# A change to a kernel

A Trainium2 kernel in Tile for eight cores. Each change is traced through the code before it is run; then its result is given, and at the end why.

## The inputs

From the reference program:

~~~python
kernel_name = 'mk_early_fusion_d1_tok_img1024_r4_c20d71'
~~~

The reference program's inputs, by name, type and shape, before any split over the cores:

~~~text
x: bfloat16 [64, 3, 112, 112]
txt: bfloat16 [64, 32, 256]
L0_tok_W1: bfloat16 [768, 256]
L0_tok_b1: bfloat16 [256]
L0_tok_W2: bfloat16 [256, 256]
L0_tok_b2: bfloat16 [256]
L0_attn_w_attn: bfloat16 [768, 256]
L0_attn_w_proj: bfloat16 [256, 256]
L0_ffn_ln1_w: bfloat16 [256]
L0_ffn_ln1_b: bfloat16 [256]
L0_ffn_ln2_w: bfloat16 [256]
L0_ffn_ln2_b: bfloat16 [256]
L0_ffn_attn_gate_w: bfloat16 [256, 8]
L0_ffn_q_w: bfloat16 [8, 256, 128]
L0_ffn_q_b: bfloat16 [8, 128]
L0_ffn_k_w: bfloat16 [256, 128]
L0_ffn_k_b: bfloat16 [128]
L0_ffn_v_w: bfloat16 [256, 128]
L0_ffn_v_b: bfloat16 [128]
L0_ffn_o_w: bfloat16 [8, 128, 256]
L0_ffn_o_b: bfloat16 [8, 256]
L0_ffn_rel_table: bfloat16 [129, 128]
L0_ffn_ff_gate_w: bfloat16 [256, 16]
L0_ffn_ff_w1: bfloat16 [16, 256, 128]
L0_ffn_ff_b1: bfloat16 [16, 128]
L0_ffn_ff_w2: bfloat16 [16, 128, 256]
L0_ffn_ff_b2: bfloat16 [16, 256]
~~~

## The kernel

This version passes the check below.

~~~python
import math
import concourse.bass as bass
import concourse.tile as tile
from concourse import mybir
from concourse.masks import make_identity
BF = mybir.dt.bfloat16
F32 = mybir.dt.float32
AF = mybir.ActivationFunctionType
ALU = mybir.AluOpType
AX = mybir.AxisListType
NI = 8
T = 81
NT = NI * T
D = 256
P = 108
NTILE = NT // P
EPS = 1e-5
SHIFT = 80.0
def input_shard_spec():
    return {
        "x": (("core_a", "core_b", "hbm"), None, None, None),
        "txt": (("core_a", "core_b", "hbm"), None, None),
    }
def kernel(tc: tile.TileContext, ins: dict, outs: list) -> None:
    nc = tc.nc
    out = outs[0]
    W = {k: v for k, v in ins.items()}
    with (
        tc.tile_pool(name="const", bufs=1) as cp,
        tc.tile_pool(name="work", bufs=2) as wp,
        tc.tile_pool(name="ps2", bufs=2, space=bass.MemoryType.PSUM) as pp2,
        tc.tile_pool(name="ps1", bufs=4, space=bass.MemoryType.PSUM) as pp1,
    ):
        ecm = tc.tile_pool(name="early", bufs=1)
        ep = ecm.__enter__()
        def ps_pair(dt=F32):
            return pp2.tile([128, 2, 512], F32, name="pair")
        def ps_one(shape, dt=F32):
            return pp1.tile(shape, dt, name="one")
        xs = ep.tile([56, 3, 16, 112], BF, name="xs")
        xap = ins["x"][:, :, :, :].rearrange("b c (gh py) w -> b gh c (py w)", py=16)
        for c in range(3):
            nc.sync.dma_start(
                out=xs[:, c].rearrange("p a w -> p (a w)"),
                in_=xap[:, :, c, :],
            )
        w1 = ep.tile([128, 6, D], BF, name="w1")
        nc.scalar.dma_start(out=w1[:], in_=W["L0_tok_W1"][:, :].rearrange("(kc p) d -> p kc d", p=128))
        wa = ep.tile([128, 6, D], BF, name="wa")
        nc.scalar.dma_start(out=wa[:], in_=W["L0_attn_w_attn"][:, :].rearrange("(oc p) c -> p oc c", p=128))
        wpn = ep.tile([128, 2, D], BF, name="wpn")
        nc.scalar.dma_start(out=wpn[:], in_=W["L0_attn_w_proj"][:, :].rearrange("(oc p) c -> p oc c", p=128))
        vrow = ep.tile([38, 128], BF, name="vrow")
        nc.vector.memset(vrow[:], 0.0)
        o = 0
        VOFF = {}
        for nm, n in (("L0_tok_b1", 2), ("L0_ffn_ln1_w", 2), ("L0_ffn_ln1_b", 2), ("L0_ffn_ln2_w", 2),
                      ("L0_ffn_ln2_b", 2), ("L0_ffn_q_b", 8), ("L0_ffn_k_b", 1), ("L0_ffn_v_b", 1), ("L0_ffn_ff_b1", 16)):
            a = W[nm]
            src = a[:, :] if len(a.shape) == 2 else a[:].rearrange("(n p) -> n p", p=128)
            nc.gpsimd.dma_start(out=vrow[o:o + n, :], in_=src)
            VOFF[nm] = o
            o += n
        w2 = ep.tile([128, 2, D], BF, name="w2")
        nc.sync.dma_start(out=w2[:], in_=W["L0_tok_W2"][:, :].rearrange("(kc p) d -> p kc d", p=128))
        base = ep.tile([P, NTILE, D], BF, name="base")
        b2 = W["L0_tok_b2"]
        nc.sync.dma_start(
            out=base[:].rearrange("p j d -> p (j d)").rearrange("p (j d) -> p j d", d=D),
            in_=b2[:].rearrange("(o j d) -> o j d", o=1, j=1).to_broadcast([P, NTILE, D]),
        )
        for i in range(NI):
            t0, t1 = i * T + 49, (i + 1) * T
            while t0 < t1:
                j = t0 // P
                te = min(t1, (j + 1) * P)
                s = t0 - (i * T + 49)
                nc.sync.dma_start(out=base[t0 - j * P:te - j * P, j, :], in_=ins["txt"][i, s:s + te - t0, :])
                t0 = te
        qw = cp.tile([128, 8, 2, 128], BF, name="qw")
        for c in range(2):
            nc.sync.dma_start(out=qw[:, :, c, :], in_=W["L0_ffn_q_w"][:, :, :].rearrange("e (c p) h -> c p e h", p=128)[c])
        kw = cp.tile([128, 2, 128], BF, name="kw")
        nc.sync.dma_start(out=kw[:], in_=W["L0_ffn_k_w"][:, :].rearrange("(c p) h -> p c h", p=128))
        vw = cp.tile([128, 2, 128], BF, name="vw")
        nc.sync.dma_start(out=vw[:], in_=W["L0_ffn_v_w"][:, :].rearrange("(c p) h -> p c h", p=128))
        agw = cp.tile([128, 2, 8], BF, name="agw")
        nc.sync.dma_start(out=agw[:], in_=W["L0_ffn_attn_gate_w"][:, :].rearrange("(c p) h -> p c h", p=128))
        fgw = cp.tile([128, 2, 16], BF, name="fgw")
        nc.sync.dma_start(out=fgw[:], in_=W["L0_ffn_ff_gate_w"][:, :].rearrange("(c p) h -> p c h", p=128))
        rt = cp.tile([128, 2, 128], BF, name="rt")
        nc.sync.dma_start(out=rt[:, 0, :], in_=W["L0_ffn_rel_table"][0:128, :])
        nc.sync.dma_start(out=rt[0:1, 1, :], in_=W["L0_ffn_rel_table"][128:129, :])
        ow = cp.tile([128, 8, D], BF, name="ow")
        nc.sync.dma_start(out=ow[:], in_=W["L0_ffn_o_w"][:, :, :].rearrange("e h d -> h e d"))
        ob = cp.tile([8, D], BF, name="ob")
        nc.sync.dma_start(out=ob[:], in_=W["L0_ffn_o_b"][:, :])
        fb2 = cp.tile([16, D], BF, name="fb2")
        nc.sync.dma_start(out=fb2[:], in_=W["L0_ffn_ff_b2"][:, :])
        fw1 = cp.tile([128, 16, 2, 128], BF, name="fw1")
        for c in range(2):
            nc.sync.dma_start(out=fw1[:, :, c, :], in_=W["L0_ffn_ff_w1"][:, :, :].rearrange("e (c p) h -> c p e h", p=128)[c])
        fw2 = cp.tile([128, 16, D], BF, name="fw2")
        nc.sync.dma_start(out=fw2[:], in_=W["L0_ffn_ff_w2"][:, :, :].rearrange("e h d -> h e d"))
        ident = cp.tile([128, 128], BF, name="ident")
        make_identity(nc, ident[:])
        eps_t = cp.tile([128, 1], F32, name="eps_t")
        nc.vector.memset(eps_t[:], EPS)
        shift_t = cp.tile([128, 1], F32, name="shift_t")
        nc.vector.memset(shift_t[:], -SHIFT)
        ones = cp.tile([128, 1], BF, name="ones")
        nc.vector.memset(ones[:], 1.0)
        pm = cp.tile([128, 2], F32, name="pm")
        pmf = ep.tile([128, 2, 4, 32], BF, name="pmf")
        nc.gpsimd.memset(pmf[:], 0.0)
        for par in range(2):
            nc.gpsimd.tensor_copy(
                pmf[:, par, :, par * 16:par * 16 + 16],
                ident[:].rearrange("p (b r) -> p b r", r=32)[:, :, par * 16:par * 16 + 16],
            )
        nc.vector.reduce_sum(pm[:], pmf[:].rearrange("p a b r -> p a (b r)"), axis=AX.X)
        nc.vector.tensor_scalar_mul(pm[:], pm[:], 0.25)
        E = cp.tile([T, 16, T], BF, name="E")
        dk = ep.tile([T, T], F32, name="dk")
        nc.gpsimd.iota(dk[:], pattern=[[-1, T]], base=0, channel_multiplier=1, allow_small_or_imprecise_dtypes=True)
        dkm = ep.tile([T, T], F32, name="dkm")
        nc.gpsimd.tensor_scalar_min(dkm[:], dk[:], 0.0)
        c01 = ep.tile([T, T], BF, name="c01")
        nc.gpsimd.memset(c01[:], 1.0)
        nc.gpsimd.affine_select(out=c01[:], in_=c01[:], pattern=[[1, T]], compare_op=ALU.is_ge, fill=0.0, base=0, channel_multiplier=-1)
        HORD = []
        for r in range(4):
            for m in range(2):
                for par in range(2):
                    HORD.append(8 * m + 2 * r + par)
        for idx, h in enumerate(HORD):
            slope = 2.0 ** (-0.5 * (h + 1))
            nc.scalar.activation(E[:, idx, :], dkm[:], AF.Exp, scale=slope)
        nc.gpsimd.tensor_tensor(E[:], E[:], c01[:].rearrange("k (o q) -> k o q", o=1).to_broadcast([T, 16, T]), ALU.mult)
        sel = cp.tile([16, 16, 128], BF, name="sel")
        nc.gpsimd.tensor_copy(sel[:], ident[:16, :16].rearrange("p (e o) -> p e o", o=1).to_broadcast([16, 16, 128]))
        vT = cp.tile([128, 38], F32, name="vT")
        tp = ps_one([128, 38], BF)
        nc.tensor.transpose(tp[:], vrow[:], ident[:38, :38])
        nc.vector.tensor_copy(vT[:], tp[:])
        def vec(nm, i=0):
            return vT[:, VOFF[nm] + i:VOFF[nm] + i + 1]
        waT = cp.tile([128, 2, 768], BF, name="waT")
        for c in range(2):
            tp = ps_one([128, 768], BF)
            for oc in range(6):
                nc.tensor.transpose(tp[:, oc * 128:(oc + 1) * 128], wa[:, oc, c * 128:(c + 1) * 128], ident[:])
            nc.vector.tensor_copy(waT[:, c, :], tp[:])
        wpT = cp.tile([128, 2, D], BF, name="wpT")
        tp = ps_one([128, 2, D], BF)
        for c in range(2):
            for oc in range(2):
                nc.tensor.transpose(tp[:, c, oc * 128:(oc + 1) * 128], wpn[:, oc, c * 128:(c + 1) * 128], ident[:])
        nc.vector.tensor_copy(wpT[:], tp[:])
        SC = 128.0 ** -0.5
        R = cp.tile([128, 161 + 47], BF, name="R")
        rbe = cp.tile([128, 2], F32, name="rbe")
        tp = ps_one([128, 2, 128], BF)
        nc.tensor.transpose(tp[:, 0, :], rt[:, 0, :], ident[:])
        nc.tensor.transpose(tp[:, 1, 0:1], rt[0:1, 1, :], ident[0:1, 0:1])
        nc.vector.tensor_scalar_mul(rbe[:, 0:1], tp[:, 0, 0:1], SC)
        nc.vector.tensor_scalar_mul(rbe[:, 1:2], tp[:, 1, 0:1], SC)
        nc.vector.tensor_scalar_mul(R[:, 16:144], tp[:, 0, :], SC)
        nc.vector.tensor_copy(R[:, 0:16], rbe[:, 0:1].to_broadcast([128, 16]))
        nc.vector.tensor_copy(R[:, 144:208], rbe[:, 1:2].to_broadcast([128, 64]))
        vbd = ep.tile([128, 8, 8], BF, name="vbd")
        nc.vector.memset(vbd[:], 0.0)
        nc.vector.tensor_copy(vbd[:].rearrange("p a b -> p (a b)")[:, 0:64:9], vec("L0_ffn_v_b").to_broadcast([128, 8]))
        b1d = ep.tile([128, 16, 16], BF, name="b1d")
        nc.vector.memset(b1d[:], 0.0)
        o1 = VOFF["L0_ffn_ff_b1"]
        nc.vector.tensor_copy(b1d[:].rearrange("p a b -> p (a b)")[:, 0:256:17], vT[:, o1:o1 + 16])
        nb1 = cp.tile([128, 16], F32, name="nb1")
        nc.vector.tensor_scalar_mul(nb1[:], vT[:, o1:o1 + 16], -1.0)
        Cm = cp.tile([8, D], BF, name="Cm")
        C2 = cp.tile([16, D], BF, name="C2")
        def build_consts():
            ps = ps_one([8, D])
            for e in range(8):
                nc.tensor.matmul(ps[:], vbd[:, e, :], ow[:, e, :], start=(e == 0), stop=(e == 7))
            nc.vector.tensor_tensor(Cm[:], ps[:], ob[:], ALU.add)
            ps = ps_one([16, D])
            for e in range(16):
                nc.tensor.matmul(ps[:], b1d[:, e, :], fw2[:, e, :], start=(e == 0), stop=(e == 15))
            nc.vector.tensor_tensor(C2[:], ps[:], fb2[:], ALU.add)
        pT = ep.tile([128, 6, 392], BF, name="pT")
        xr = ep.tile([56, 3, 7, 16, 16], BF, name="xr")
        for c in range(3):
            nc.vector.tensor_copy(xr[:, c], xs[:, c].rearrange("p py (gw px) -> p gw py px", gw=7))
            tp = ps_one([128, 2, 392], BF)
            for hf in range(2):
                for gw in range(7):
                    nc.tensor.transpose(
                        tp[:, hf, gw * 56:(gw + 1) * 56],
                        xr[:, c, gw, hf * 8:(hf + 1) * 8, :].rearrange("p a b -> p (a b)"),
                        ident[:56, :56],
                    )
            if c == 1:
                nc.scalar.copy(pT[:, 2 * c:2 * c + 2, :], tp[:])
            else:
                nc.vector.tensor_copy(pT[:, 2 * c:2 * c + 2, :], tp[:])
        sT = ep.tile([128, 2, NI, T], BF, name="sT")
        nc.gpsimd.memset(sT[:], 0.0)
        for dh in range(2):
            ps = ps_one([128, 392])
            for kc in range(6):
                nc.tensor.matmul(ps[:], w1[:, kc, dh * 128:(dh + 1) * 128], pT[:, kc, :], start=(kc == 0), stop=(kc == 5))
            for b in range(0, NI, 4):
                nc.scalar.activation(
                    sT[:, dh, b:b + 4, 0:49].rearrange("p b (gh gw) -> p b gh gw", gw=7),
                    ps[:].rearrange("p (gw b gh) -> p b gh gw", gw=7, b=8)[:, b:b + 4],
                    AF.Silu, bias=vec("L0_tok_b1", dh),
                )
        sTf = sT[:].rearrange("p c b t -> p c (b t)")
        h = cp.tile([P, NTILE, D], F32, name="h")
        xT = cp.tile([128, 2, NT], BF, name="xT")
        Qm = cp.tile([128, 2, 2, NT], BF, name="Qm")
        kT = cp.tile([128, 2, NT], BF, name="kT")
        Vx = cp.tile([T, NI, 16, 17], BF, name="Vx")
        nc.gpsimd.memset(Vx[:, :, :, 16:17], 1.0)
        yT = cp.tile([128, 2, NT], BF, name="yT")
        src = cp.tile([P, NTILE, D], F32, name="src")
        x1T = cp.tile([128, 2, NT], BF, name="x1T")
        qT = cp.tile([128, 8, NT], BF, name="qT")
        k2T = cp.tile([128, NT + 47], BF, name="k2T")
        nc.gpsimd.memset(k2T[:, NT:], 0.0)
        V2 = cp.tile([T, NI, 128], BF, name="V2")
        ctT = cp.tile([128, 8, NT], BF, name="ctT")
        gT = cp.tile([8, NT], BF, name="gT")
        x2 = cp.tile([P, NTILE, D], F32, name="x2")
        hx = cp.tile([P, NTILE, D], F32, name="hx")
        x2T = cp.tile([128, 2, NT], BF, name="x2T")
        g2T = cp.tile([16, NT], BF, name="g2T")
        fin = cp.tile([P, NTILE, D], BF, name="fin")
        def stats(srct, ha, nm):
            mv = wp.tile([P, 3, 2], F32, name="mv" + nm)
            for jj in range(3):
                st = wp.tile([P, 6], F32, name="st" + nm)
                nc.vector.bn_stats(st[:], srct[:, ha * 3 + jj, :])
                nc.vector.bn_aggr(mv[:, jj, :], st[:])
            return mv
        def rsqrt(dst, var, nm):
            ln = wp.tile([P, 3], F32, name="ln" + nm)
            nc.scalar.activation(ln[:], var, AF.Ln, bias=eps_t[:P, :])
            nc.scalar.activation(dst, ln[:], AF.Exp, scale=-0.5)
        def to_T(srct, ha, mv, rs, dstT, w=None, b=None, nm=""):
            tp = ps_one([128, 2, 324], BF)
            for jj in range(3):
                xb = wp.tile([P, D], BF, name="xb")
                nc.vector.tensor_scalar(xb[:], srct[:, ha * 3 + jj, :], mv[:, jj, 0:1], rs[:, jj:jj + 1], ALU.subtract, ALU.mult)
                for c in range(2):
                    nc.tensor.transpose(tp[:, c, jj * P:(jj + 1) * P], xb[:, c * 128:(c + 1) * 128], ident[:P, :P])
            sl = slice(ha * 324, (ha + 1) * 324)
            if w is None:
                nc.vector.tensor_copy(dstT[:, :, sl], tp[:])
            else:
                nc.vector.tensor_scalar(dstT[:, 0, sl], tp[:, 0, :], vec(w, 0), vec(b, 0), ALU.mult, ALU.add)
                nc.scalar.activation(dstT[:, 1, sl], tp[:, 1, :], AF.Identity, bias=vec(b, 1), scale=vec(w, 1))
        def tok_out(ha):
            for jj in range(3):
                j = ha * 3 + jj
                ps = ps_one([P, D])
                for c in range(2):
                    nc.tensor.matmul(ps[:], sTf[:, c, j * P:(j + 1) * P], w2[:, c, :], start=(c == 0), stop=(c == 1))
                nc.vector.tensor_tensor(h[:, j, :], ps[:], base[:, j, :], ALU.add)
        def attn_qkv(ha):
            mv = stats(h, ha, "a")
            rs = wp.tile([P, 3], F32, name="rsa")
            rsqrt(rs[:], mv[:, :, 1], "a")
            to_T(h, ha, mv, rs, xT)
            sl = slice(ha * 324, (ha + 1) * 324)
            for m in range(2):
                ps = ps_one([128, 324])
                for c in range(2):
                    nc.tensor.matmul(ps[:], waT[:, c, m * 128:(m + 1) * 128], xT[:, c, sl], start=(c == 0), stop=(c == 1))
                nc.scalar.activation(Qm[:, m, 0, sl], ps[:], AF.Copy, scale=pm[:, 0:1])
                nc.vector.tensor_scalar_mul(Qm[:, m, 1, sl], ps[:], pm[:, 1:2])
                ps = ps_one([128, 324])
                for c in range(2):
                    nc.tensor.matmul(ps[:], waT[:, c, 256 + m * 128:256 + (m + 1) * 128], xT[:, c, sl], start=(c == 0), stop=(c == 1))
                nc.vector.tensor_copy(kT[:, m, sl], ps[:])
            for i2 in range(2):
                ps = ps_one([128, 2, D])
                i0 = ha * 4 + i2 * 2
                for ii in range(2):
                    for c in range(2):
                        nc.tensor.matmul(ps[:T, ii, :], xT[:, c, (i0 + ii) * T:(i0 + ii + 1) * T], waT[:, c, 512:768], start=(c == 0), stop=(c == 1))
                nc.scalar.copy(Vx[:, i0:i0 + 2, :, 0:16], ps[:T].rearrange("p i (hh d) -> p i hh d", d=16))
        def attn_core(ha):
            tp = ps_one([128, 2, 4, 82], BF)
            for ii in range(4):
                i = ha * 4 + ii
                s0 = i * T
                PT = wp.tile([T, 16 * T + 47], BF, name="PT", bufs=3)
                nc.gpsimd.memset(PT[:, 16 * T:], 0.0)
                for rp in range(2):
                    S = ps_pair()
                    for r2 in range(2):
                        r = rp * 2 + r2
                        for m in range(2):
                            nc.tensor.matmul(
                                S[:T, r2, m * 162:(m + 1) * 162],
                                kT[32 * r:32 * r + 32, m, s0:s0 + T],
                                Qm[32 * r:32 * r + 32, m, :, s0:s0 + T],
                                start=True, stop=True,
                            )
                    nc.scalar.activation(
                        PT[:, rp * 648:(rp + 1) * 648].rearrange("p (a b) -> p a b", a=2),
                        S[:T, :, 0:324], AF.Exp)
                nc.vector.tensor_tensor(PT[:, 0:1296], PT[:, 0:1296], E[:].rearrange("p a q -> p (a q)"), ALU.mult)
                yps = ps_one([128, 16, 17])
                for idx, hd in enumerate(HORD):
                    nc.tensor.matmul(yps[:, hd, :], PT[:, idx * T:idx * T + 128], Vx[:, i, hd, :], start=True, stop=True)
                rc = wp.tile([T, 16], F32, name="rc")
                nc.vector.reciprocal(rc[:], yps[:T, :, 16])
                yb = wp.tile([T, 16, 16], BF, name="yb")
                nc.vector.tensor_tensor(yb[:], yps[:T, :, 0:16], rc[:].rearrange("p (a o) -> p a o", o=1).to_broadcast([T, 16, 16]), ALU.mult)
                ybf = yb[:].rearrange("p a b -> p (a b)")
                for c in range(2):
                    nc.tensor.transpose(tp[:, c, ii, 0:T], ybf[:, c * 128:(c + 1) * 128], ident[:T, :T])
            sl = slice(ha * 324, (ha + 1) * 324)
            nc.scalar.copy(yT[:, :, sl].rearrange("p c (i t) -> p c i t", t=T), tp[:, :, :, 0:T])
            for jj in range(3):
                j = ha * 3 + jj
                ps = ps_one([P, D])
                for c in range(2):
                    nc.tensor.matmul(ps[:], yT[:, c, j * P:(j + 1) * P], wpT[:, c, :], start=(c == 0), stop=(c == 1))
                nc.vector.tensor_tensor(h[:, j, :], ps[:], h[:, j, :], ALU.add)
        def topk_gates(lg, n, a, E_, G, nm):
            l = wp.tile([n, a, E_], F32, name="l" + nm)
            nc.vector.tensor_copy(l[:], lg)
            m8 = wp.tile([n, a, 8], F32, name="m8" + nm)
            for k in range(a):
                nc.vector.max(out=m8[:, k, :], in_=l[:, k, :])
            d = wp.tile([n, a, E_], F32, name="d" + nm)
            nc.vector.tensor_tensor(d[:], l[:], m8[:, :, 0:1].to_broadcast([n, a, E_]), ALU.subtract)
            nc.scalar.activation(d[:], d[:], AF.Exp)
            mk = wp.tile([n, a, E_], F32, name="mk" + nm)
            nc.vector.tensor_tensor(mk[:], l[:], m8[:, :, 1:2].to_broadcast([n, a, E_]), ALU.is_ge)
            nc.vector.tensor_tensor(mk[:], mk[:], d[:], ALU.mult)
            s = wp.tile([n, a], F32, name="s" + nm)
            nc.vector.reduce_sum(s[:], mk[:], axis=AX.X)
            nc.vector.reciprocal(s[:], s[:])
            nc.vector.tensor_tensor(G, mk[:], s[:].rearrange("p (a o) -> p a o", o=1).to_broadcast([n, a, E_]), ALU.mult)
        def moa_qkv(ha):
            mv = stats(h, ha, "b")
            r1 = wp.tile([P, 3], F32, name="r1")
            rsqrt(r1[:], mv[:, :, 1], "b1")
            v2 = wp.tile([P, 3], F32, name="v2")
            nc.vector.tensor_tensor(v2[:], r1[:], r1[:], ALU.mult)
            nc.vector.tensor_tensor(v2[:], v2[:], mv[:, :, 1], ALU.mult)
            r2 = wp.tile([P, 3], F32, name="r2")
            rsqrt(r2[:], v2[:], "b2")
            nc.vector.tensor_tensor(r2[:], r2[:], r1[:], ALU.mult)
            to_T(h, ha, mv, r2, x1T, "L0_ffn_ln1_w", "L0_ffn_ln1_b")
            for jj in range(3):
                j = ha * 3 + jj
                nc.gpsimd.tensor_scalar(src[:, j, :], h[:, j, :], mv[:, jj, 0:1], r1[:, jj:jj + 1], ALU.subtract, ALU.mult)
            sl = slice(ha * 324, (ha + 1) * 324)
            lg = ps_one([128, 4, 8])
            for ii in range(4):
                i = ha * 4 + ii
                for c in range(2):
                    nc.tensor.matmul(lg[:T, ii, :], x1T[:, c, i * T:(i + 1) * T], agw[:, c, :], start=(c == 0), stop=(c == 1))
            G = wp.tile([T, 4, 8], F32, name="G")
            topk_gates(lg[:T], T, 4, 8, G[:], "g1")
            Gb = wp.tile([T, 4, 8], BF, name="Gb")
            nc.vector.tensor_copy(Gb[:], G[:])
            ps = ps_one([128, 324])
            for c in range(2):
                nc.tensor.matmul(ps[:], kw[:, c, :], x1T[:, c, sl], start=(c == 0), stop=(c == 1))
            km = wp.tile([128, 4], F32, name="km")
            nc.vector.reduce_sum(km[:], ps[:].rearrange("p (i t) -> p i t", t=T), axis=AX.X)
            nc.vector.tensor_scalar_mul(km[:], km[:], -1.0 / T)
            for ii in range(4):
                nc.vector.tensor_scalar(k2T[:, (ha * 4 + ii) * T:(ha * 4 + ii + 1) * T], ps[:, ii * T:(ii + 1) * T],
                                        km[:, ii:ii + 1], SC, ALU.add, ALU.mult)
            ps = ps_one([128, 4, 128])
            for ii in range(4):
                i = ha * 4 + ii
                for c in range(2):
                    nc.tensor.matmul(ps[:T, ii, :], x1T[:, c, i * T:(i + 1) * T], vw[:, c, :], start=(c == 0), stop=(c == 1))
            nc.scalar.copy(V2[:, ha * 4:ha * 4 + 4, :], ps[:T])
            for e in range(8):
                ps = ps_one([128, 324])
                for c in range(2):
                    nc.tensor.matmul(ps[:], qw[:, e, c, :], x1T[:, c, sl], start=(c == 0), stop=(c == 1))
                if e % 2 == 0:
                    nc.scalar.activation(qT[:, e, sl], ps[:], AF.Identity, bias=vec("L0_ffn_q_b", e))
                else:
                    nc.vector.tensor_scalar_add(qT[:, e, sl], ps[:], vec("L0_ffn_q_b", e))
            gtp = ps_one([8, 4, 82], BF)
            for ii in range(4):
                nc.tensor.transpose(gtp[:, ii, 0:T], Gb[:, ii, :], ident[:T, :T])
            nc.vector.tensor_copy(gT[:, sl].rearrange("p (i t) -> p i t", t=T), gtp[:, :, 0:T])
            return G
        QB = [(0, 14), (14, 14), (28, 14), (42, 13), (55, 13), (68, 13)]
        def moa_core(ha, G):
            PT2 = wp.tile([T, 32 * T + 47], BF, name="PT2")
            nc.gpsimd.memset(PT2[:, 32 * T:], 0.0)
            qv = qT[:].rearrange("p e (i t) -> p e i t", t=T)
            for q0, nb in QB:
                S = ps_one([128, 512])
                Sv = S[:, 0:32 * nb].rearrange("p (i e q) -> p i e q", i=4, e=8)
                for ii in range(4):
                    i = ha * 4 + ii
                    nc.tensor.matmul(Sv[:, ii], k2T[:, i * T:i * T + 128], qv[:, :, i, q0:q0 + nb],
                                     start=(ii == 0), stop=False, skip_group_check=True)
                for q in range(nb):
                    st = 80 - (q0 + q)
                    nc.tensor.matmul(Sv[:, :, :, q], R[:, st:st + 128],
                                     qv[:, :, ha * 4:ha * 4 + 4, q0 + q].rearrange("p e i -> p i e"),
                                     start=False, stop=(q == nb - 1), skip_group_check=True)
                nc.scalar.activation(
                    PT2[:, 0:32 * T].rearrange("p (g q) -> p g q", q=T)[:, :, q0:q0 + nb],
                    S[:T, 0:32 * nb].rearrange("p (g q) -> p g q", q=nb), AF.Exp, bias=shift_t[:T, :])
            sm = ps_one([128, 32])
            for j in range(32):
                nc.tensor.matmul(sm[:, j:j + 1], PT2[:, j * T:j * T + 128], ones[:T, :], start=True, stop=True)
            f = wp.tile([T, 32], F32, name="f")
            nc.vector.reciprocal(f[:], sm[:T, :])
            fbf = wp.tile([T, 32], BF, name="fbf")
            nc.vector.tensor_tensor(fbf[:], f[:], G[:].rearrange("p a e -> p (a e)"), ALU.mult)
            for ii in range(4):
                i = ha * 4 + ii
                fb = ps_pair()
                cx = ps_pair()
                fbs = wp.tile([128, 2, 324], BF, name="fbs")
                for e in range(8):
                    nc.tensor.matmul(fb[:, e // 4, (e % 4) * T:(e % 4 + 1) * T], fbf[:, ii * 8 + e:ii * 8 + e + 1].to_broadcast([T, 128]),
                                     ident[:T, :T], start=True, stop=True)
                for g in range(2):
                    nc.tensor.matmul(cx[:, g, 0:324], V2[:, i, :], PT2[:, (ii * 8 + g * 4) * T:(ii * 8 + g * 4 + 4) * T], start=True, stop=True)
                nc.scalar.copy(fbs[:], fb[:, :, 0:324])
                nc.vector.tensor_tensor(
                    ctT[:, :, i * T:(i + 1) * T].rearrange("p (a e) q -> p a e q", a=2),
                    cx[:, :, 0:324].rearrange("p a (e q) -> p a e q", e=4), fbs[:].rearrange("p a (e q) -> p a e q", e=4), ALU.mult)
            for jj in range(3):
                j = ha * 3 + jj
                ps = ps_one([P, D])
                tsl = slice(j * P, (j + 1) * P)
                nc.tensor.matmul(ps[:], gT[:, tsl], Cm[:], start=True, stop=False)
                for e in range(8):
                    nc.tensor.matmul(ps[:], ctT[:, e, tsl], ow[:, e, :], start=False, stop=(e == 7))
                nc.vector.tensor_tensor(x2[:, j, :], ps[:], src[:, j, :], ALU.add)
                nc.gpsimd.tensor_tensor(hx[:, j, :], x2[:, j, :], h[:, j, :], ALU.add)
        def moe(ha):
            mv = stats(x2, ha, "c")
            rs = wp.tile([P, 3], F32, name="rsc")
            rsqrt(rs[:], mv[:, :, 1], "c")
            to_T(x2, ha, mv, rs, x2T, "L0_ffn_ln2_w", "L0_ffn_ln2_b")
            sl = slice(ha * 324, (ha + 1) * 324)
            lg = ps_one([P, 3, 16])
            for jj in range(3):
                j = ha * 3 + jj
                for c in range(2):
                    nc.tensor.matmul(lg[:, jj, :], x2T[:, c, j * P:(j + 1) * P], fgw[:, c, :], start=(c == 0), stop=(c == 1))
            G2 = wp.tile([P, 3, 16], BF, name="G2")
            topk_gates(lg[:], P, 3, 16, G2[:], "g2")
            gtp = ps_one([16, 324], BF)
            for jj in range(3):
                nc.tensor.transpose(gtp[:, jj * P:(jj + 1) * P], G2[:, jj, :], ident[:P, :P])
            nc.vector.tensor_copy(g2T[:, sl], gtp[:])
            acc = [ps_pair(), ps_pair()]
            def av(jj):
                return acc[jj // 2][:P, jj % 2, 0:D]
            for jj in range(3):
                nc.tensor.matmul(av(jj), g2T[:, ha * 324 + jj * P:ha * 324 + (jj + 1) * P], C2[:], start=True, stop=False)
            for e in range(16):
                gb = ps_one([128, 324])
                nc.tensor.matmul(gb[:], sel[:, e, :], g2T[:, sl], start=True, stop=True)
                gbs = wp.tile([128, 324], BF, name="gbs")
                nc.scalar.copy(gbs[:], gb[:])
                ps = ps_one([128, 324])
                for c in range(2):
                    nc.tensor.matmul(ps[:], fw1[:, e, c, :], x2T[:, c, sl], start=(c == 0), stop=(c == 1))
                hT = wp.tile([128, 324], BF, name="hT", bufs=3)
                nc.vector.scalar_tensor_tensor(hT[:], ps[:], nb1[:, e:e + 1], gbs[:], ALU.max, ALU.mult)
                for jj in range(3):
                    nc.tensor.matmul(av(jj), hT[:, jj * P:(jj + 1) * P], fw2[:, e, :], start=False, stop=(e == 15))
            for jj in range(3):
                j = ha * 3 + jj
                nc.vector.tensor_tensor(fin[:, j, :], av(jj), hx[:, j, :], ALU.add)
        for ha in range(2):
            tok_out(ha)
        for ha in range(2):
            attn_qkv(ha)
        build_consts()
        ecm.__exit__(None, None, None)
        lcm = tc.tile_pool(name="late", bufs=1, reuse_waits="tile")
        lp = lcm.__enter__()
        every = lp.tile([P, 8, NTILE, D], BF, name="every")
        for ha in range(2):
            attn_core(ha)
        Gs = [moa_qkv(ha) for ha in range(2)]
        for ha in range(2):
            moa_core(ha, Gs[ha])
        for ha in range(2):
            moe(ha)
        with tc.collective(replica_groups=[list(range(8))], shared_outs=[every[:]], sems=1) as cc:
            (recv,) = cc.sems
            cc.remote_dma_broadcast_einops(
                every[:].rearrange("p r a f -> p r (a f)"), fin[:].rearrange("p a f -> p (a f)"),
                remote_sem=recv, repeat="R p f -> S p R f")
            cc.wait_inc(recv, 16, acquire=[every[:]])
        ov = out[:, :, :].rearrange("b t d -> (b t) d").rearrange("(r j p) d -> p r j d", r=8, p=P)
        nc.sync.dma_start(out=ov, in_=every[:])
        lcm.__exit__(None, None, None)
~~~

## The check

Each version is built for the chip and then run in the instruction-level simulator with its race detector on. The run must end, and the outputs must be finite and agree with the reference within bounds. A version can fail by a data race, a semaphore race, a deadlock, NaN or inf, wrong values, a read of memory that it has not written, or a refusal by the build. The simulator fills memory that was never written with NaN and refuses most reads of bytes that still belong to an earlier tile. Tile gives a tile its slot at its first write; tiles of one tag take their slots in the order in which the code first writes them, while other ready work may be reordered; a deadlock over slots is found when the kernel is built.

## Change 1, to the kernel above

~~~diff
--- before.py
+++ after.py
@@ -16,6 +16,8 @@
 NTILE = NT // P
 EPS = 1e-5
 SHIFT = 80.0
+ACT_E = (1, 3, 5, 7, 9, 11, 13, 15)
+GRP = (((0, 3),), ((0, 2), (2, 1)))
 def input_shard_spec():
     return {
         "x": (("core_a", "core_b", "hbm"), None, None, None),
@@ -37,73 +39,60 @@
             return pp2.tile([128, 2, 512], F32, name="pair")
         def ps_one(shape, dt=F32):
             return pp1.tile(shape, dt, name="one")
+        ident = cp.tile([128, 128], BF, name="ident")
+        make_identity(nc, ident[:])
         xs = ep.tile([56, 3, 16, 112], BF, name="xs")
         xap = ins["x"][:, :, :, :].rearrange("b c (gh py) w -> b gh c (py w)", py=16)
         for c in range(3):
-            nc.sync.dma_start(
-                out=xs[:, c].rearrange("p a w -> p (a w)"),
-                in_=xap[:, :, c, :],
-            )
+            nc.sync.dma_start(out=xs[:, c].rearrange("p a w -> p (a w)"), in_=xap[:, :, c, :])
         w1 = ep.tile([128, 6, D], BF, name="w1")
         nc.scalar.dma_start(out=w1[:], in_=W["L0_tok_W1"][:, :].rearrange("(kc p) d -> p kc d", p=128))
-        wa = ep.tile([128, 6, D], BF, name="wa")
-        nc.scalar.dma_start(out=wa[:], in_=W["L0_attn_w_attn"][:, :].rearrange("(oc p) c -> p oc c", p=128))
-        wpn = ep.tile([128, 2, D], BF, name="wpn")
-        nc.scalar.dma_start(out=wpn[:], in_=W["L0_attn_w_proj"][:, :].rearrange("(oc p) c -> p oc c", p=128))
         vrow = ep.tile([38, 128], BF, name="vrow")
-        nc.vector.memset(vrow[:], 0.0)
         o = 0
         VOFF = {}
         for nm, n in (("L0_tok_b1", 2), ("L0_ffn_ln1_w", 2), ("L0_ffn_ln1_b", 2), ("L0_ffn_ln2_w", 2),
                       ("L0_ffn_ln2_b", 2), ("L0_ffn_q_b", 8), ("L0_ffn_k_b", 1), ("L0_ffn_v_b", 1), ("L0_ffn_ff_b1", 16)):
+            VOFF[nm] = (o, n)
+            o += n
+        def load_vec(eng, nm):
+            o, n = VOFF[nm]
             a = W[nm]
-            src = a[:, :] if len(a.shape) == 2 else a[:].rearrange("(n p) -> n p", p=128)
-            nc.gpsimd.dma_start(out=vrow[o:o + n, :], in_=src)
-            VOFF[nm] = o
-            o += n
+            eng.dma_start(out=vrow[o:o + n, :], in_=a[:, :] if len(a.shape) == 2 else a[:].rearrange("(n p) -> n p", p=128))
         w2 = ep.tile([128, 2, D], BF, name="w2")
-        nc.sync.dma_start(out=w2[:], in_=W["L0_tok_W2"][:, :].rearrange("(kc p) d -> p kc d", p=128))
-        base = ep.tile([P, NTILE, D], BF, name="base")
-        b2 = W["L0_tok_b2"]
-        nc.sync.dma_start(
-            out=base[:].rearrange("p j d -> p (j d)").rearrange("p (j d) -> p j d", d=D),
-            in_=b2[:].rearrange("(o j d) -> o j d", o=1, j=1).to_broadcast([P, NTILE, D]),
-        )
-        for i in range(NI):
-            t0, t1 = i * T + 49, (i + 1) * T
-            while t0 < t1:
-                j = t0 // P
-                te = min(t1, (j + 1) * P)
-                s = t0 - (i * T + 49)
-                nc.sync.dma_start(out=base[t0 - j * P:te - j * P, j, :], in_=ins["txt"][i, s:s + te - t0, :])
-                t0 = te
+        nc.scalar.dma_start(out=w2[:], in_=W["L0_tok_W2"][:, :].rearrange("(kc p) d -> p kc d", p=128))
+        txt = ep.tile([128, 2, D], BF, name="txt")
+        nc.sync.dma_start(out=txt[:], in_=ins["txt"][:, :, :].rearrange("(a b) t d -> (b t) a d", a=2))
+        b2 = ep.tile([1, D], BF, name="b2")
+        nc.scalar.dma_start(out=b2[:], in_=W["L0_tok_b2"][:].rearrange("(o d) -> o d", o=1))
+        wa = ep.tile([128, 6, D], BF, name="wa")
+        nc.sync.dma_start(out=wa[:], in_=W["L0_attn_w_attn"][:, :].rearrange("(oc p) c -> p oc c", p=128))
+        wpn = ep.tile([128, 2, D], BF, name="wpn")
+        nc.sync.dma_start(out=wpn[:], in_=W["L0_attn_w_proj"][:, :].rearrange("(oc p) c -> p oc c", p=128))
+        for nm in VOFF:
+            load_vec(nc.gpsimd, nm)
+        rt = ep.tile([128, 2, 128], BF, name="rt")
+        nc.scalar.dma_start(out=rt[:, 0, :], in_=W["L0_ffn_rel_table"][0:128, :])
+        nc.scalar.dma_start(out=rt[0:1, 1, :], in_=W["L0_ffn_rel_table"][128:129, :])
         qw = cp.tile([128, 8, 2, 128], BF, name="qw")
-        for c in range(2):
-            nc.sync.dma_start(out=qw[:, :, c, :], in_=W["L0_ffn_q_w"][:, :, :].rearrange("e (c p) h -> c p e h", p=128)[c])
+        nc.sync.dma_start(out=qw[:].rearrange("p e c h -> p (e c) h"), in_=W["L0_ffn_q_w"][:, :, :].rearrange("e (c p) h -> p (e c) h", p=128))
         kw = cp.tile([128, 2, 128], BF, name="kw")
-        nc.sync.dma_start(out=kw[:], in_=W["L0_ffn_k_w"][:, :].rearrange("(c p) h -> p c h", p=128))
+        nc.scalar.dma_start(out=kw[:], in_=W["L0_ffn_k_w"][:, :].rearrange("(c p) h -> p c h", p=128))
         vw = cp.tile([128, 2, 128], BF, name="vw")
-        nc.sync.dma_start(out=vw[:], in_=W["L0_ffn_v_w"][:, :].rearrange("(c p) h -> p c h", p=128))
+        nc.scalar.dma_start(out=vw[:], in_=W["L0_ffn_v_w"][:, :].rearrange("(c p) h -> p c h", p=128))
         agw = cp.tile([128, 2, 8], BF, name="agw")
         nc.sync.dma_start(out=agw[:], in_=W["L0_ffn_attn_gate_w"][:, :].rearrange("(c p) h -> p c h", p=128))
         fgw = cp.tile([128, 2, 16], BF, name="fgw")
         nc.sync.dma_start(out=fgw[:], in_=W["L0_ffn_ff_gate_w"][:, :].rearrange("(c p) h -> p c h", p=128))
-        rt = cp.tile([128, 2, 128], BF, name="rt")
-        nc.sync.dma_start(out=rt[:, 0, :], in_=W["L0_ffn_rel_table"][0:128, :])
-        nc.sync.dma_start(out=rt[0:1, 1, :], in_=W["L0_ffn_rel_table"][128:129, :])
         ow = cp.tile([128, 8, D], BF, name="ow")
         nc.sync.dma_start(out=ow[:], in_=W["L0_ffn_o_w"][:, :, :].rearrange("e h d -> h e d"))
         ob = cp.tile([8, D], BF, name="ob")
         nc.sync.dma_start(out=ob[:], in_=W["L0_ffn_o_b"][:, :])
         fb2 = cp.tile([16, D], BF, name="fb2")
         nc.sync.dma_start(out=fb2[:], in_=W["L0_ffn_ff_b2"][:, :])
-        fw1 = cp.tile([128, 16, 2, 128], BF, name="fw1")
-        for c in range(2):
-            nc.sync.dma_start(out=fw1[:, :, c, :], in_=W["L0_ffn_ff_w1"][:, :, :].rearrange("e (c p) h -> c p e h", p=128)[c])
         fw2 = cp.tile([128, 16, D], BF, name="fw2")
         nc.sync.dma_start(out=fw2[:], in_=W["L0_ffn_ff_w2"][:, :, :].rearrange("e h d -> h e d"))
-        ident = cp.tile([128, 128], BF, name="ident")
-        make_identity(nc, ident[:])
+        fw1 = cp.tile([128, 16, 2, 128], BF, name="fw1")
+        nc.sync.dma_start(out=fw1[:].rearrange("p e c h -> p (e c) h"), in_=W["L0_ffn_ff_w1"][:, :, :].rearrange("e (c p) h -> p (e c) h", p=128))
         eps_t = cp.tile([128, 1], F32, name="eps_t")
         nc.vector.memset(eps_t[:], EPS)
         shift_t = cp.tile([128, 1], F32, name="shift_t")
@@ -111,15 +100,18 @@
         ones = cp.tile([128, 1], BF, name="ones")
         nc.vector.memset(ones[:], 1.0)
         pm = cp.tile([128, 2], F32, name="pm")
-        pmf = ep.tile([128, 2, 4, 32], BF, name="pmf")
-        nc.gpsimd.memset(pmf[:], 0.0)
-        for par in range(2):
-            nc.gpsimd.tensor_copy(
-                pmf[:, par, :, par * 16:par * 16 + 16],
-                ident[:].rearrange("p (b r) -> p b r", r=32)[:, :, par * 16:par * 16 + 16],
-            )
-        nc.vector.reduce_sum(pm[:], pmf[:].rearrange("p a b r -> p a (b r)"), axis=AX.X)
+        nc.vector.reduce_sum(
+            pm[:].rearrange("p (a o) -> p a o", o=1),
+            ident[:].rearrange("p (b a r) -> p a b r", a=2, r=16), axis=AX.XY)
+        Sel = ep.tile([128, 4 * T], BF, name="Sel")
+        nc.vector.memset(Sel[:], 0.0)
+        for i in range(4):
+            nc.vector.tensor_copy(Sel[32 * i:32 * i + 32, i * T + 49:(i + 1) * T], ident[32 * i:32 * i + 32, 32 * i:32 * i + 32])
+        imask = ep.tile([1, 4, T], BF, name="imask")
+        nc.vector.memset(imask[:], 1.0)
+        nc.vector.memset(imask[:, :, 49:], 0.0)
         nc.vector.tensor_scalar_mul(pm[:], pm[:], 0.25)
+        nc.scalar.preload_act_table_set("natural_log_exp_and_others")
         E = cp.tile([T, 16, T], BF, name="E")
         dk = ep.tile([T, T], F32, name="dk")
         nc.gpsimd.iota(dk[:], pattern=[[-1, T]], base=0, channel_multiplier=1, allow_small_or_imprecise_dtypes=True)
@@ -137,14 +129,46 @@
             slope = 2.0 ** (-0.5 * (h + 1))
             nc.scalar.activation(E[:, idx, :], dkm[:], AF.Exp, scale=slope)
         nc.gpsimd.tensor_tensor(E[:], E[:], c01[:].rearrange("k (o q) -> k o q", o=1).to_broadcast([T, 16, T]), ALU.mult)
-        sel = cp.tile([16, 16, 128], BF, name="sel")
-        nc.gpsimd.tensor_copy(sel[:], ident[:16, :16].rearrange("p (e o) -> p e o", o=1).to_broadcast([16, 16, 128]))
+        pT = ep.tile([128, 6, 392], BF, name="pT")
+        xr = ep.tile([56, 3, 7, 16, 16], BF, name="xr")
+        for c in range(3):
+            xv = xs[:, c].rearrange("p py (gw px) -> p gw py px", gw=7)
+            if c == 1:
+                nc.scalar.copy(xr[:, c], xv)
+            else:
+                nc.vector.tensor_copy(xr[:, c], xv)
+            tp = ps_one([128, 2, 392], BF)
+            for hf in range(2):
+                for gw in range(7):
+                    nc.tensor.transpose(
+                        tp[:, hf, gw * 56:(gw + 1) * 56],
+                        xr[:, c, gw, hf * 8:(hf + 1) * 8, :].rearrange("p a b -> p (a b)"),
+                        ident[:56, :56],
+                    )
+            if c == 1:
+                nc.scalar.copy(pT[:, 2 * c:2 * c + 2, :], tp[:])
+            else:
+                nc.vector.tensor_copy(pT[:, 2 * c:2 * c + 2, :], tp[:])
         vT = cp.tile([128, 38], F32, name="vT")
         tp = ps_one([128, 38], BF)
         nc.tensor.transpose(tp[:], vrow[:], ident[:38, :38])
         nc.vector.tensor_copy(vT[:], tp[:])
         def vec(nm, i=0):
-            return vT[:, VOFF[nm] + i:VOFF[nm] + i + 1]
+            return vT[:, VOFF[nm][0] + i:VOFF[nm][0] + i + 1]
+        sT = ep.tile([128, 2, NI, T], BF, name="sT")
+        nc.gpsimd.memset(sT[:, :, :, 49:], 0.0)
+        nc.scalar.preload_act_table_set("silu_and_others")
+        for dh in range(2):
+            ps = ps_one([128, 392])
+            for kc in range(6):
+                nc.tensor.matmul(ps[:], w1[:, kc, dh * 128:(dh + 1) * 128], pT[:, kc, :], start=(kc == 0), stop=(kc == 5))
+            for b in range(0, NI, 4):
+                nc.scalar.activation(
+                    sT[:, dh, b:b + 4, 0:49].rearrange("p b (gh gw) -> p b gh gw", gw=7),
+                    ps[:].rearrange("p (gw b gh) -> p b gh gw", gw=7, b=8)[:, b:b + 4],
+                    AF.Silu, bias=vec("L0_tok_b1", dh),
+                )
+        nc.scalar.preload_act_table_set("natural_log_exp_and_others")
         waT = cp.tile([128, 2, 768], BF, name="waT")
         for c in range(2):
             tp = ps_one([128, 768], BF)
@@ -173,8 +197,10 @@
         nc.vector.tensor_copy(vbd[:].rearrange("p a b -> p (a b)")[:, 0:64:9], vec("L0_ffn_v_b").to_broadcast([128, 8]))
         b1d = ep.tile([128, 16, 16], BF, name="b1d")
         nc.vector.memset(b1d[:], 0.0)
-        o1 = VOFF["L0_ffn_ff_b1"]
-        nc.vector.tensor_copy(b1d[:].rearrange("p a b -> p (a b)")[:, 0:256:17], vT[:, o1:o1 + 16])
+        o1 = VOFF["L0_ffn_ff_b1"][0]
+        for e in range(16):
+            if e not in ACT_E:
+                nc.vector.tensor_copy(b1d[:, e, e:e + 1], vT[:, o1 + e:o1 + e + 1])
         nb1 = cp.tile([128, 16], F32, name="nb1")
         nc.vector.tensor_scalar_mul(nb1[:], vT[:, o1:o1 + 16], -1.0)
         Cm = cp.tile([8, D], BF, name="Cm")
@@ -188,34 +214,6 @@
             for e in range(16):
                 nc.tensor.matmul(ps[:], b1d[:, e, :], fw2[:, e, :], start=(e == 0), stop=(e == 15))
             nc.vector.tensor_tensor(C2[:], ps[:], fb2[:], ALU.add)
-        pT = ep.tile([128, 6, 392], BF, name="pT")
-        xr = ep.tile([56, 3, 7, 16, 16], BF, name="xr")
-        for c in range(3):
-            nc.vector.tensor_copy(xr[:, c], xs[:, c].rearrange("p py (gw px) -> p gw py px", gw=7))
-            tp = ps_one([128, 2, 392], BF)
-            for hf in range(2):
-                for gw in range(7):
-                    nc.tensor.transpose(
-                        tp[:, hf, gw * 56:(gw + 1) * 56],
-                        xr[:, c, gw, hf * 8:(hf + 1) * 8, :].rearrange("p a b -> p (a b)"),
-                        ident[:56, :56],
-                    )
-            if c == 1:
-                nc.scalar.copy(pT[:, 2 * c:2 * c + 2, :], tp[:])
-            else:
-                nc.vector.tensor_copy(pT[:, 2 * c:2 * c + 2, :], tp[:])
-        sT = ep.tile([128, 2, NI, T], BF, name="sT")
-        nc.gpsimd.memset(sT[:], 0.0)
-        for dh in range(2):
-            ps = ps_one([128, 392])
-            for kc in range(6):
-                nc.tensor.matmul(ps[:], w1[:, kc, dh * 128:(dh + 1) * 128], pT[:, kc, :], start=(kc == 0), stop=(kc == 5))
-            for b in range(0, NI, 4):
-                nc.scalar.activation(
-                    sT[:, dh, b:b + 4, 0:49].rearrange("p b (gh gw) -> p b gh gw", gw=7),
-                    ps[:].rearrange("p (gw b gh) -> p b gh gw", gw=7, b=8)[:, b:b + 4],
-                    AF.Silu, bias=vec("L0_tok_b1", dh),
-                )
         sTf = sT[:].rearrange("p c b t -> p c (b t)")
         h = cp.tile([P, NTILE, D], F32, name="h")
         xT = cp.tile([128, 2, NT], BF, name="xT")
@@ -265,9 +263,12 @@
             for jj in range(3):
                 j = ha * 3 + jj
                 ps = ps_one([P, D])
-                for c in range(2):
-                    nc.tensor.matmul(ps[:], sTf[:, c, j * P:(j + 1) * P], w2[:, c, :], start=(c == 0), stop=(c == 1))
-                nc.vector.tensor_tensor(h[:, j, :], ps[:], base[:, j, :], ALU.add)
+                tl = slice(jj * P, (jj + 1) * P)
+                nc.tensor.matmul(ps[:], Sel[:, tl], txt[:, ha, :], start=True, stop=False)
+                nc.tensor.matmul(ps[:], imask[:].rearrange("o i t -> o (i t)")[:, tl], b2[:], start=False, stop=False)
+                for c in range(2):
+                    nc.tensor.matmul(ps[:], sTf[:, c, j * P:(j + 1) * P], w2[:, c, :], start=False, stop=(c == 1))
+                nc.scalar.copy(h[:, j, :], ps[:])
         def attn_qkv(ha):
             mv = stats(h, ha, "a")
             rs = wp.tile([P, 3], F32, name="rsa")
@@ -426,20 +427,20 @@
             nc.vector.reciprocal(f[:], sm[:T, :])
             fbf = wp.tile([T, 32], BF, name="fbf")
             nc.vector.tensor_tensor(fbf[:], f[:], G[:].rearrange("p a e -> p (a e)"), ALU.mult)
+            row = wp.tile([1, 16 * 324], BF, name="row", bufs=1)
+            frow = row[:, 0:32 * T]
+            nc.sync.dma_start(out=frow, in_=fbf[:])
+            fbc = wp.tile([128, T, 4, 8], BF, name="fbc", bufs=1)
+            nc.gpsimd.partition_broadcast(fbc[:].rearrange("p t a e -> p (t a e)"), frow, channels=128)
             for ii in range(4):
                 i = ha * 4 + ii
-                fb = ps_pair()
                 cx = ps_pair()
-                fbs = wp.tile([128, 2, 324], BF, name="fbs")
-                for e in range(8):
-                    nc.tensor.matmul(fb[:, e // 4, (e % 4) * T:(e % 4 + 1) * T], fbf[:, ii * 8 + e:ii * 8 + e + 1].to_broadcast([T, 128]),
-                                     ident[:T, :T], start=True, stop=True)
                 for g in range(2):
                     nc.tensor.matmul(cx[:, g, 0:324], V2[:, i, :], PT2[:, (ii * 8 + g * 4) * T:(ii * 8 + g * 4 + 4) * T], start=True, stop=True)
-                nc.scalar.copy(fbs[:], fb[:, :, 0:324])
                 nc.vector.tensor_tensor(
                     ctT[:, :, i * T:(i + 1) * T].rearrange("p (a e) q -> p a e q", a=2),
-                    cx[:, :, 0:324].rearrange("p a (e q) -> p a e q", e=4), fbs[:].rearrange("p a (e q) -> p a e q", e=4), ALU.mult)
+                    cx[:, :, 0:324].rearrange("p a (e q) -> p a e q", e=4),
+                    fbc[:, :, ii, :].rearrange("p q (a e) -> p a e q", a=2), ALU.mult)
             for jj in range(3):
                 j = ha * 3 + jj
                 ps = ps_one([P, D])
@@ -466,26 +467,48 @@
             for jj in range(3):
                 nc.tensor.transpose(gtp[:, jj * P:(jj + 1) * P], G2[:, jj, :], ident[:P, :P])
             nc.vector.tensor_copy(g2T[:, sl], gtp[:])
-            acc = [ps_pair(), ps_pair()]
-            def av(jj):
-                return acc[jj // 2][:P, jj % 2, 0:D]
-            for jj in range(3):
-                nc.tensor.matmul(av(jj), g2T[:, ha * 324 + jj * P:ha * 324 + (jj + 1) * P], C2[:], start=True, stop=False)
-            for e in range(16):
-                gb = ps_one([128, 324])
-                nc.tensor.matmul(gb[:], sel[:, e, :], g2T[:, sl], start=True, stop=True)
-                gbs = wp.tile([128, 324], BF, name="gbs")
-                nc.scalar.copy(gbs[:], gb[:])
-                ps = ps_one([128, 324])
-                for c in range(2):
-                    nc.tensor.matmul(ps[:], fw1[:, e, c, :], x2T[:, c, sl], start=(c == 0), stop=(c == 1))
-                hT = wp.tile([128, 324], BF, name="hT", bufs=3)
-                nc.vector.scalar_tensor_tensor(hT[:], ps[:], nb1[:, e:e + 1], gbs[:], ALU.max, ALU.mult)
-                for jj in range(3):
-                    nc.tensor.matmul(av(jj), hT[:, jj * P:(jj + 1) * P], fw2[:, e, :], start=False, stop=(e == 15))
-            for jj in range(3):
-                j = ha * 3 + jj
-                nc.vector.tensor_tensor(fin[:, j, :], av(jj), hx[:, j, :], ALU.add)
+            grow = wp.tile([1, 16 * 324], BF, name="row", bufs=1)
+            nc.sync.dma_start(out=grow[:], in_=g2T[:, sl])
+            gbc = wp.tile([128, 16, 324], BF, name="gbc", bufs=1)
+            nc.gpsimd.partition_broadcast(gbc[:].rearrange("p e t -> p (e t)"), grow[:], channels=128)
+            for t0, nt in GRP[ha]:
+                acc = ps_pair()
+                def av(jj):
+                    return acc[:P, jj // 2, (jj % 2) * D:(jj % 2 + 1) * D]
+                h0, s0 = t0 * P, ha * 324 + t0 * P
+                n = nt * P
+                for jj in range(nt):
+                    nc.tensor.matmul(av(jj), g2T[:, s0 + jj * P:s0 + (jj + 1) * P], C2[:], start=(jj % 2 == 0), stop=False,
+                                     skip_group_check=True)
+                for e in range(16):
+                    ps = ps_one([128, 324])
+                    for c in range(2):
+                        nc.tensor.matmul(ps[:, 0:n], fw1[:, e, c, :], x2T[:, c, s0:s0 + n], start=(c == 0), stop=(c == 1))
+                    hT = wp.tile([128, 324], BF, name="hT", bufs=3)
+                    if e in ACT_E:
+                        hr = wp.tile([128, 324], BF, name="hr", bufs=3)
+                        nc.scalar.activation(hr[:, 0:n], ps[:, 0:n], AF.Relu, bias=vec("L0_ffn_ff_b1", e))
+                        nc.gpsimd.tensor_tensor(hT[:, 0:n], hr[:, 0:n], gbc[:, e, h0:h0 + n], ALU.mult)
+                    else:
+                        nc.vector.scalar_tensor_tensor(hT[:, 0:n], ps[:, 0:n], nb1[:, e:e + 1], gbc[:, e, h0:h0 + n], ALU.max, ALU.mult)
+                    for jj in range(nt):
+                        nc.tensor.matmul(av(jj), hT[:, jj * P:(jj + 1) * P], fw2[:, e, :], start=False, stop=(e == 15),
+                                         skip_group_check=True)
+                for jj in range(nt):
+                    j = ha * 3 + t0 + jj
+                    nc.vector.tensor_tensor(fin[:, j, :], av(jj), hx[:, j, :], ALU.add)
+                send(ha * 3 + t0, nt)
+        def send(j0, nj):
+            et = lp.tile([P, 8, nj, D], BF, name="every%d" % j0)
+            with tc.collective(replica_groups=[list(range(8))], shared_outs=[et[:]], sems=1) as cc:
+                (recv,) = cc.sems
+                cc.remote_dma_broadcast_einops(
+                    et[:].rearrange("p r a f -> p r (a f)"), fin[:, j0:j0 + nj, :].rearrange("p a f -> p (a f)"),
+                    remote_sem=recv, repeat="R p f -> S p R f")
+                cc.wait_inc(recv, 16, acquire=[et[:]])
+            ov = out[:, :, :].rearrange("b t d -> (b t) d").rearrange("(r j p) d -> p r j d", r=8, p=P)
+            for jj in range(nj):
+                nc.sync.dma_start(out=ov[:, :, j0 + jj, :], in_=et[:, :, jj, :])
         for ha in range(2):
             tok_out(ha)
         for ha in range(2):
@@ -494,20 +517,13 @@
         ecm.__exit__(None, None, None)
         lcm = tc.tile_pool(name="late", bufs=1, reuse_waits="tile")
         lp = lcm.__enter__()
-        every = lp.tile([P, 8, NTILE, D], BF, name="every")
-        for ha in range(2):
-            attn_core(ha)
-        Gs = [moa_qkv(ha) for ha in range(2)]
-        for ha in range(2):
-            moa_core(ha, Gs[ha])
-        for ha in range(2):
-            moe(ha)
-        with tc.collective(replica_groups=[list(range(8))], shared_outs=[every[:]], sems=1) as cc:
-            (recv,) = cc.sems
-            cc.remote_dma_broadcast_einops(
-                every[:].rearrange("p r a f -> p r (a f)"), fin[:].rearrange("p a f -> p (a f)"),
-                remote_sem=recv, repeat="R p f -> S p R f")
-            cc.wait_inc(recv, 16, acquire=[every[:]])
-        ov = out[:, :, :].rearrange("b t d -> (b t) d").rearrange("(r j p) d -> p r j d", r=8, p=P)
-        nc.sync.dma_start(out=ov, in_=every[:])
+        attn_core(0)
+        Gs = [None, None]
+        Gs[0] = moa_qkv(0)
+        attn_core(1)
+        moa_core(0, Gs[0])
+        Gs[1] = moa_qkv(1)
+        moe(0)
+        moa_core(1, Gs[1])
+        moe(1)
         lcm.__exit__(None, None, None)
~~~

### Trace

1. The hunks in order.
 - Constants `ACT_E` and `GRP`.
 - `ident` built earlier. Loads re-queued: `txt` [128,2,256] and `b2` [1,256] replace `base`; `rt` moves to the early pool; `qw` and `fw1` become single DMAs. `nc.vector.memset(vrow[:], 0.0)` goes, and `VOFF` holds pairs.
 - `pm` from `ident` by an XY reduction; `Sel`, `imask` and table preloads are new.
 - `sel` removed; patch and silu code moved up; the `sT` memset covers columns 49 on.
 - `b1d` diagonal only for e not in `ACT_E`.
 - `tok_out` becomes four accumulating matmuls and a ScalarE copy.
 - `moa_core`: `row`, `fbc` and `partition_broadcast` replace `fb`/`fbs`.
 - `moe`: `grow`, `gbc`, one pair tile per group, `hr`; `send` with three late tiles.
 - Phase order interleaved.

2. `vrow`: who writes the rows that `nc.tensor.transpose(tp[:], vrow[:], ident[:38, :38])` reads? The tile is `ep.tile([38, 128], BF)`. The writes are `eng.dma_start(out=vrow[o:o + n, :], ...)`, with offsets: tok_b1 0-1, ln1_w 2-3, ln1_b 4-5, ln2_w 6-7, ln2_b 8-9, q_b 10-17, k_b 18, v_b 19, ff_b1 20-35. The counts sum to 2+2+2+2+2+8+1+1+16 = 36, so rows 36 and 37 get no DMA. In the passing code the memset over all 38 rows wrote them. No printed line now does.

3. Does anything narrow that read? The operand is `vrow[:]`, 38 partitions, and `nc.vector.tensor_copy(vT[:], tp[:])` copies all 38 columns. `vec` and `nb1` use columns 0 to 35 only (20+16 = 36), so the stale columns feed no formula. The read itself still takes place: 2 rows of 128 bf16 never written, holding NaN in the simulator. The Trainium skill describes a TensorE transpose as a matmul with identity, `out = in.T @ identity`, so those rows are operands of the instruction. Nothing earlier fills those bytes under that name, since `vrow` is an early-pool tile with one slot.

4. `sT`: are all columns written without the full memset? Silu writes 0:49 for b 0-3 and 4-7, both dh; GpSimd writes 49:81. All 81 are covered.

5. `tok_out`: `Sel` block i has rows 32i..32i+31 and columns 81i+49..81i+80. For i=3 the columns are 292..323, the last of 324. `txt` partition b*32+t with a=ha holds image 4*ha+b, which agrees. `imask` is 1 on 0..48 and adds `b2` only there, as `base` did. `start=True` appears once per PSUM tile and stop falls on c=1. The sum matches.

6. `pm`: index 32b+16a+r gives a sum of 1 where (p%32)//16 = a, times 0.25. The old reduction gave the same value.

7. `b1d`: even e keeps max(x,-b)·g and needs the b·g·fw2 term in `C2`. Odd e uses Relu(x+b) on ScalarE and has a zero diagonal, since the tile's memset zeroes it. Consistent, and each diagonal copy has source and destination on the same 128 partitions.

8. `moe` PSUM: for the three-tile group, jj=0 and 1 share bank 0 at columns 0:256 and 256:512, and jj=2 takes bank 1. `start=(jj % 2 == 0)` clears the bank's bits at jj=0; does jj=1 with start False add stale data? The Trainium skill's PSUM page says first_mm clears bits over the whole 2 KiB bank on the written quadrants, and a later matmul overwrites where the bit is clear. 108 partitions touch all four quadrants for both. Matmuls complete in program order, so jj=1 overwrites. For `GRP[1]`, (0,2) then (2,1) take separate pair tiles, s0 = 324 then 540, with n = 216 then 108. In range.

9. Broadcast rows: `fbf` [81,32] is 2592 elements, order (t a e), into `row[:, 0:32 * T]`; `fbc` is [128,81,4,8], and `fbc[:, :, ii, :]` reads t, e. `g2T[:, sl]` is 16×324 = 5184, the full row, order (e t). The tiles `row` and `grow` share the one slot of tag `row` and are first written as moa_core(0), moe(0), moa_core(1), moe(1); each broadcast is the row's last reader, so no cycle shows. Every operand is SBUF, legal for GpSimd.

10. `hr` and `gbc` on GpSimd are SBUF too; ScalarE reads the PSUM. Tag `pair` has two slots of two banks and `one` four banks: 8 in all, and `acc` now holds one pair at a time rather than two.

11. Space, in bytes padded to 32. Constants come to about 112416. Early is 42176, with `xs` and `xr` 10752 each, `pT` 4704 and `sT` 2592. Work is about 55232, with `row` and `gbc` 10368 each, `PT2` 10560, `PT` 8064 and `fbc` 5184. The sum is 209824 against about 208 KiB, so it fits by about 3 KiB. The late tiles need 12288+8192+4096 = 24576, less than early.

12. `send`: `et` tiles have distinct tags, each with its own collective, and `wait_inc(recv, 16, acquire=[et[:]])` precedes the output reads. Columns j0+jj cover 0-2, 3-4 and 5. `lp` is assigned before `moe(0)` runs. How `tc.collective` assigns its semaphores over three uses is not printed. `fin` slices are written just before each send.

13. Phase order: attn_core(1) precedes moa_qkv(1), and moa_core(ha) precedes moe(ha). `Gs[0]` is set before its use. `preload_act_table_set` is not described by the Trainium skill, so its acceptance is unsettled.

14. Weighing. Steps 2 and 3 hold on every schedule: rows 36 and 37 of `vrow` are read at the `vT` transpose, near the start, with no writer. The open points in 12 and 13 are possibilities only. The forecast is a read of never-written memory, which would first appear at that transpose; NaN reported from it is the nearest alternative label.

Verdict before the run: it reads memory that it has not written, or goes out of bounds (chance of passing: 8 in 100).

### Result

The version produced NaN or inf.

~~~text
concourse.bass_interp.WorkerFailure: Worker process crashed during simulation: 1 (exit code 1), 2 (exit code 1), 3 (exit code 1), 4 (exit code 1), 5 (exit code 1), 6 (exit code 1), 7 (exit code 1), 8 (exit code 1)
Worker 1 raised bass_rust.NonfiniteError: one_261 has 256 nan elements, 5.263157894736842%
(The other workers' errors are in this exception's `raised`, and on stderr.)
~~~

## Trying a fix

Steps 2 and 3 found this fault. In `one_261`, 256 elements at 5.263157894736842% give 4864 in all, which is 128 × 38, the shape of the `tp` that takes the `vrow` transpose; 256 is 2 × 128, its columns 36 and 37. The removed memset has to return ahead of the loads.

~~~diff
--- before.py
+++ after.py
@@ -49,4 +49,5 @@
         nc.scalar.dma_start(out=w1[:], in_=W["L0_tok_W1"][:, :].rearrange("(kc p) d -> p kc d", p=128))
         vrow = ep.tile([38, 128], BF, name="vrow")
+        nc.vector.memset(vrow[:], 0.0)
         o = 0
         VOFF = {}
~~~

The memset writes all 38 rows before `load_vec` overwrites 36 of them, as in the passing kernel, so the transpose reads only finite values. It adds no tile and no space. The run stopped near the start, so later parts are untested: the broadcasts through `row`, the shared PSUM bank of `acc`, and above all the semaphores of the three collectives. The arithmetic of those parts agrees on recount, which favours a pass. Chance of passing: 77 in 100.

The patched version read memory that it had not written, or went out of bounds.

~~~text
concourse.bass_interp.WorkerFailure: Worker process crashed during simulation: 1 (exit code 1), 2 (exit code 1), 3 (exit code 1), 4 (exit code 1), 5 (exit code 1), 6 (exit code 1), 7 (exit code 1), 8 (exit code 1)
Worker 1 raised RuntimeError: Attempt to read data for sbuf tensor k2T_348 (id: 58) accessed memory that's partially uninitialized
(The other workers' errors are in this exception's `raised`, and on stderr.)
~~~

### A second try, on top of the first

The first try's cause was right and its NaN is gone; a second fault that it hid now shows. `moa_core` reads `k2T[:, i * T:i * T + 128]`. For ha=0 and i=3 that is columns 243 to 370. `moa_qkv(0)` writes 0 to 323 and the memset only 648 on, so columns 324 to 370 wait for `moa_qkv(1)`. The change set this off by placing `moa_core(0, Gs[0])` before `Gs[1] = moa_qkv(1)`; both halves of `k2T` used to be written first. Those 47 columns only fill rows of `S` above `S[:T]`, so any finite value serves. Starting the memset at column 324 supplies it and keeps the new phase order. The other 128-wide windows, in `PT`, `PT2` and `R`, stay inside written columns.

~~~diff
--- before.py
+++ after.py
@@ -228,5 +228,5 @@
         qT = cp.tile([128, 8, NT], BF, name="qT")
         k2T = cp.tile([128, NT + 47], BF, name="k2T")
-        nc.gpsimd.memset(k2T[:, NT:], 0.0)
+        nc.gpsimd.memset(k2T[:, NT // 2:], 0.0)
         V2 = cp.tile([T, NI, 128], BF, name="V2")
         ctT = cp.tile([128, 8, NT], BF, name="ctT")
~~~

The memset now covers columns 324 to 694, so the window of image 3 reads finite zeros, and the later writes of `moa_qkv(1)` to 324 to 647 wait for the memset, the first of them also for those reads. No space or tile is added. The broadcasts, the group sums in `acc` and the three collectives may still be unreached by any run. A semaphore race between successive sends is the main remaining risk; the recounted indices favour a pass. Chance of passing: 75 in 100.

The patched version passed the check.

The run confirms that the memsets of `vrow` and of `k2T` together let the whole program pass, the three collectives included; it was not run on a chip. Both memsets only quiet the check: the zeros they add reach no output. The restored `vrow` memset takes back one removed line, and the new phase order stays. The wider `k2T` memset adds a wait before the writes of `moa_qkv(1)`. A `vrow` of 36 rows, with its readers cut to match, would also do.

## Why change 1 failed

The rule is the checker's: memory that was never written holds NaN, and a non-finite tile can stop the run when it is read. Before the change the memset of `vrow` protected the two rows that no load fills.

The second fault has the neighbouring rule: most reads over memory that is partly unwritten are refused, whether or not their result is used. In `k2T` the order of the phases gave the protection, since both halves were written before the first `moa_core`.

On a chip. Only the checker objects to this; by the code and the pages no harm to the result on a chip follows (not run).

The trace in hindsight. The cause of the first failure was reached: steps 2 and 3 decided it, and both hold. Step 14 expected a read of unwritten memory and named NaN from that transpose as the alternative; NaN is how it was reported.

Since simulation began, the build accepted the kernel, which settles step 11's space and step 13's doubt about `preload_act_table_set` being accepted. The patched version passed with its three collectives, so step 12's open point brought no fault under the check.

Step 13 checked the new order but passed over the window that `moa_core(0)` reads past its own half of `k2T`; the first try's run reported it. Step 14 weighed only `vrow`, and so missed this second fault.

To carry over. When a change deletes or narrows a memset, add up what the remaining writes cover and compare with the extent of every later read, even when the surplus elements feed nothing. When a change reorders phases, do the same for every read window that runs past its own phase's part of a tile.
